# A change to a kernel

A Trainium2 kernel in Tile for eight cores. Each change is traced through the code before it is run; then its result is given, and at the end why.

## The inputs

From the reference program:

~~~python
kernel_name = 'mk_macaron_d1_jaxref_r4_378460'
~~~

The reference program's inputs, by name, type and shape, before any split over the cores:

~~~text
L0_attn_x: bfloat16 [8, 1024, 256]
L0_attn_W_attn: bfloat16 [768, 256]
L0_attn_b_attn: bfloat16 [768]
L0_attn_W_proj: bfloat16 [256, 256]
L0_attn_b_proj: bfloat16 [256]
L0_attn_rel_emb: bfloat16 [32, 16]
L0_ffn_in_proj_w: bfloat16 [768, 256]
L0_ffn_in_proj_b: bfloat16 [768]
L0_ffn_out_proj_w: bfloat16 [256, 256]
L0_ffn_out_proj_b: bfloat16 [256]
L0_ffn_ln1_g: bfloat16 [256]
L0_ffn_ln1_b: bfloat16 [256]
L0_ffn_ln2_g: bfloat16 [256]
L0_ffn_ln2_b: bfloat16 [256]
L0_ffn_wg: bfloat16 [256, 8]
L0_ffn_w1: bfloat16 [8, 256, 1024]
L0_ffn_b1: bfloat16 [8, 1024]
L0_ffn_w2: bfloat16 [8, 1024, 256]
L0_ffn_b2: bfloat16 [8, 256]
~~~

## The kernel

This version passes the check below.

~~~python
import math
from contextlib import nullcontext
import ml_dtypes
import numpy as np
import concourse.bass as bass
import concourse.tile as tile
from concourse import mybir
F32 = mybir.dt.float32
BF = mybir.dt.bfloat16
ACT = mybir.ActivationFunctionType
ALU = mybir.AluOpType
AX = mybir.AxisListType
NCH = 8
LN_EPS = 1e-5
CAP = 1024.0
LIMIT = 72.0
def input_shard_spec():
    ax = ("core_a", "core_b", "hbm")
    return {
        "L0_ffn_w1": (ax, None, None),
        "L0_ffn_b1": (ax, None),
        "L0_ffn_w2": (ax, None, None),
        "L0_ffn_b2": (ax, None),
    }
def _bf_consts():
    p = np.arange(128)
    l, i = p // 16, p % 16
    ident = np.eye(128)
    m1 = (l[:, None] == l[None, :]) & (i[:, None] < i[None, :])
    sel = l[:, None] == np.arange(8)[None, :]
    l64 = np.arange(128) % 8
    rows = (np.arange(128) < 64)[:, None]
    la = (l64[:, None] == l[None, :]) & rows
    lb = (l64[:, None] < l[None, :]) & rows
    k = np.arange(256) % 32
    mask = np.where((p[:, None] % 32) // 8 == k[None, :] // 8, 0.0, -30000.0)
    bones = p[:, None] // 16 == np.arange(8)[None, :]
    return np.concatenate([ident, m1, sel, la, lb, ident[::-1], mask, bones], axis=1).astype(ml_dtypes.bfloat16)
def _lc_table():
    l = np.arange(128) // 16
    r = np.arange(64)
    out = np.zeros((8, 64, 128))
    for c in range(8):
        out[c] = ((r % 8)[:, None] == l[None, :]) & ((r // 8) < c)[:, None]
    return out.astype(ml_dtypes.bfloat16)
def _f_consts():
    return np.broadcast_to(np.arange(8.0), (128, 8)).astype(np.float32)
def _t5_consts():
    t = np.arange(384)
    delta = t - 127
    rp = np.maximum(delta, 0).astype(np.int32)
    with np.errstate(divide="ignore"):
        lg = np.log(rp.astype(np.float32) / np.float32(16) + np.float32(1e-10)).astype(np.float32)
    large = 16 + (lg / np.float32(math.log(8)) * np.float32(16)).astype(np.int32)
    large = np.minimum(large, 31)
    bucket = np.where(rp < 16, rp, large)
    oh = (bucket[None, :] == np.arange(32)[:, None]).astype(np.float32)
    valid = np.broadcast_to((delta >= 0).astype(np.float32), (32, 384))
    return np.concatenate([oh, valid], axis=1).astype(ml_dtypes.bfloat16)
def kernel(tc, ins, outs):
    nc = tc.nc
    out = outs[0]
    with (
        tc.tile_pool(name="const", bufs=1) as cst,
        tc.tile_pool(name="big", bufs=1) as big,
        tc.tile_pool(name="work", bufs=2) as wk,
        tc.tile_pool(name="small", bufs=2) as sm,
        tc.tile_pool(name="dram", bufs=1, space=bass.MemoryType.DRAM) as dram,
        tc.tile_pool(name="ps2", bufs=2, space=bass.MemoryType.PSUM) as ps2,
        tc.tile_pool(name="ps1", bufs=3, space=bass.MemoryType.PSUM) as ps1,
        tc.tile_pool(name="psa", bufs=1, space=bass.MemoryType.PSUM) as psa,
    ):
        _body(tc, nc, ins, out, cst, big, wk, sm, dram, ps2, ps1, psa)
def _body(tc, nc, ins, out, cst, big, wk, sm, dram, ps2, ps1, psa):
    pid = nc.partition_id()
    nc.scalar.preload_act_table_set("natural_log_exp_and_others")
    x = ins["L0_attn_x"]
    def mm(dtype=F32):
        if dtype == F32:
            return ps1.tile([128, 512], F32, tag="mm", name="mm")
        return ps1.tile([128, 1024], BF, tag="mm", name="mmb")
    def sc2(name):
        return ps2.tile([128, 2, 512], F32, tag="sc", name=name)
    xall = big.tile([128, NCH, 256], BF, name="xall", tag="xall")
    xv = x[:, :, :].rearrange("l (j c i) d -> l c i j d", j=8, c=8)
    for l in range(8):
        eng = nc.sync if l % 2 == 0 else nc.scalar
        eng.dma_start(
            out=xall[16 * l : 16 * l + 16, :, :],
            in_=xv[l, bass.ds(pid, 1), :, :, :].rearrange("o i j d -> (o i) j d"),
        )
    cb = cst.tile([128, 912], BF, name="cb")
    nc.sync.dma_start(out=cb[:], in_=nc.inline_tensor(_bf_consts(), name="cbt")[:, :])
    ident = cb[:, 0:128]
    m1 = cb[:, 128:256]
    sel = cb[:, 256:264]
    la = cb[0:64, 264:392]
    lb = cb[0:64, 392:520]
    flip = cb[:, 520:648]
    maskt = cb[:, 648:904]
    bones = cb[:, 904:912]
    hm = cst.tile([128, 8, 128], BF, name="hm")
    nc.gpsimd.tensor_copy(hm[:], bones.unsqueeze(2).to_broadcast([128, 8, 128]))
    wnat = big.tile([128, 16, 256], BF, name="wnat", tag="s8a")
    nc.scalar.dma_start(out=wnat[:, 0:6, :], in_=ins["L0_ffn_in_proj_w"][:, :].rearrange("(m p) d -> p m d", p=128))
    nc.sync.dma_start(out=wnat[:, 6:8, :], in_=ins["L0_ffn_out_proj_w"][:, :].rearrange("(m p) d -> p m d", p=128))
    w12 = big.tile([128, 4096], BF, name="w12", tag="s8b")
    w1n = w12[:, 0:2048].rearrange("p (k f) -> p k f", k=2)
    w2n = w12[:, 2048:4096].rearrange("p (m d) -> p m d", m=8)
    nc.sync.dma_start(out=w1n, in_=ins["L0_ffn_w1"][0, :, :].rearrange("(k p) f -> p k f", p=128))
    nc.sync.dma_start(out=w2n, in_=ins["L0_ffn_w2"][0, :, :].rearrange("(m p) d -> p m d", p=128))
    iota8 = cst.tile([128, 8], F32, name="iota8")
    nc.sync.dma_start(out=iota8[:], in_=nc.inline_tensor(_f_consts(), name="cft")[:, :])
    lc = cst.tile([64, 128], BF, name="lc")
    lct = nc.inline_tensor(_lc_table(), name="lct")
    nc.sync.dma_start(out=lc[:], in_=lct[bass.ds(pid, 1), :, :].rearrange("o p f -> (o p) f"))
    nc.sync.dma_start(out=wnat[:, 8:14, :], in_=ins["L0_attn_W_attn"][:, :].rearrange("(m p) d -> p m d", p=128))
    nc.sync.dma_start(out=wnat[:, 14:16, :], in_=ins["L0_attn_W_proj"][:, :].rearrange("(m p) d -> p m d", p=128))
    t5 = cst.tile([32, 768], BF, name="t5")
    nc.sync.dma_start(out=t5[:], in_=nc.inline_tensor(_t5_consts(), name="t5t")[:, :])
    def colvec(ap, m, name):
        raw = cst.tile([128, m], BF, name=name + "_b")
        with nc.allow_non_contiguous_dma("bias vector"):
            nc.gpsimd.dma_start(out=raw[:], in_=ap.rearrange("(m p) -> p m", p=128))
        return raw
    def rowbc(ap, name, n=128):
        raw = cst.tile([n, 256], BF, name=name)
        nc.gpsimd.dma_start(out=raw[:], in_=ap.rearrange("(o d) -> o d", o=1).to_broadcast([n, 256]))
        return raw
    ipb_b = colvec(ins["L0_ffn_in_proj_b"][:], 6, "ipb")
    obbr = rowbc(ins["L0_ffn_out_proj_b"][:], "obbr", 1)
    g1_b = colvec(ins["L0_ffn_ln1_g"][:], 2, "g1")
    b1ln_c = colvec(ins["L0_ffn_ln1_b"][:], 2, "b1ln")
    wg_b = cst.tile([128, 2, 8], BF, name="wg_b")
    nc.gpsimd.dma_start(out=wg_b[:], in_=ins["L0_ffn_wg"][:, :].rearrange("(k p) e -> p k e", p=128))
    fb1_b = colvec(ins["L0_ffn_b1"][0, :], 8, "fb1")
    fb2 = cst.tile([1, 256], BF, name="fb2")
    nc.gpsimd.dma_start(out=fb2[:], in_=ins["L0_ffn_b2"][:, :])
    g1bc = rowbc(ins["L0_ffn_ln1_g"][:], "g1bc")
    b1bc = rowbc(ins["L0_ffn_ln1_b"][:], "b1bc")
    g2bc = rowbc(ins["L0_ffn_ln2_g"][:], "g2bc")
    b2bc = rowbc(ins["L0_ffn_ln2_b"][:], "b2bc")
    abv_b = colvec(ins["L0_attn_b_attn"][512:768], 2, "abv")
    pbbc = rowbc(ins["L0_attn_b_proj"][:], "pbbc")
    emb = cst.tile([32, 16], BF, name="emb")
    nc.gpsimd.dma_start(out=emb[:], in_=ins["L0_attn_rel_emb"][:, :])
    embT = cst.tile([128, 32], BF, name="embT")
    onec = cst.tile([128, 1], BF, name="onec")
    nc.vector.memset(onec[:], 1.0)
    qb_b = cst.tile([128, 2], BF, name="qb_b")
    nc.gpsimd.memset(qb_b[:], 0.0)
    with nc.allow_non_contiguous_dma("bias vector"):
        for j in range(NCH):
            nc.sync.dma_start(out=embT[16 * j : 16 * j + 16, :], in_=ins["L0_attn_rel_emb"][:, :].rearrange("b h -> h b"))
        nc.gpsimd.dma_start(out=qb_b[:], in_=ins["L0_attn_b_attn"][0:256].rearrange("(g p) -> p g", p=128))
    ipb = cst.tile([128, 2], F32, name="ipb")
    g1c = cst.tile([128, 2], F32, name="g1c")
    qb = cst.tile([128, 2], F32, name="qb")
    g2h, b2h = g2bc, b2bc
    wgs = cst.tile([128, 2, 8], BF, name="wgs")
    nc.gpsimd.tensor_copy(ipb[:], ipb_b[:, 0:2])
    nc.gpsimd.tensor_copy(g1c[:], g1_b[:])
    for k in range(2):
        nc.gpsimd.tensor_scalar(wgs[:, k, :], wg_b[:, k, :], g1c[:, k : k + 1], None, ALU.mult)
    nc.gpsimd.tensor_copy(qb[:], qb_b[:])
    nc.gpsimd.tensor_scalar(g2h[:], g2bc[:], 0.5, None, ALU.mult)
    nc.gpsimd.tensor_scalar(b2h[:], b2bc[:], 0.5, None, ALU.mult)
    eps = cst.tile([128, 1], F32, name="eps")
    nc.vector.memset(eps[:], LN_EPS)
    ones = cst.tile([1, 128], BF, name="ones")
    nc.vector.memset(ones[:], 1.0)
    obr = cst.tile([1, 256], BF, name="obr")
    pbb = cst.tile([128, 256], F32, name="pbb")
    def ln_stats(src, mv, j):
        st = sm.tile([128, 6], F32, tag="bst", name="bst", bufs=4)
        nc.vector.bn_stats(st[:], src)
        nc.vector.bn_aggr(mv[:, j, :], st[:])
    def ln_rstd(mv, n, name, nmr=False):
        lnv = sm.tile([128, n], F32, tag="lnv%d" % n, name="lnv", bufs=3)
        rs = sm.tile([128, n], F32, tag="rs%s%d" % (name, n), name="rs", bufs=3)
        nc.scalar.activation(lnv[:], mv[:, 0:n, 1], ACT.Ln, bias=eps[:])
        nc.scalar.activation(rs[:], lnv[:], ACT.Exp, scale=-0.5)
        if not nmr:
            return rs
        nm = sm.tile([128, n], F32, tag="nm%s%d" % (name, n), name="nm", bufs=3)
        nc.vector.scalar_tensor_tensor(nm[:], mv[:, 0:n, 0], -1.0, rs[:], ALU.mult, ALU.mult)
        return rs, nm
    def evac(eng, dst, src):
        if eng == "v":
            nc.vector.tensor_copy(dst, src)
        else:
            nc.scalar.copy(dst, src)
    ipT = big.tile([128, 2, 768], BF, name="ipT")
    owT = big.tile([128, 2, 256], BF, name="owT")
    waqk = big.tile([128, 2, 2, 256], BF, name="waqk")
    waV = big.tile([128, 2, 256], BF, name="waV")
    wpT = big.tile([128, 2, 256], BF, name="wpT")
    w1T = big.tile([128, 8, 256], BF, name="w1T", tag="s4")
    def transpose_to(dst_list, src_list):
        pt = mm(BF)
        for n, s in enumerate(src_list):
            nc.tensor.transpose(pt[:, 128 * n : 128 * n + 128], s, ident)
        for eng, dst, a, b, rr in dst_list:
            src = pt[:, 128 * a : 128 * b]
            if rr:
                src = src.rearrange(rr[0], **rr[1])
            evac(eng, dst, src)
    def prep_inproj():
        for k in range(2):
            transpose_to(
                [("v" if k else "s", ipT[:, k, :], 0, 6, None)],
                [wnat[:, m, 128 * k : 128 * k + 128] for m in range(6)],
            )
    def prep_outproj():
        transpose_to(
            [("v", owT[:].rearrange("p k d -> p (k d)"), 0, 4, None)],
            [wnat[:, 6 + m, 128 * k : 128 * k + 128] for k in range(2) for m in range(2)],
        )
        ps = mm()
        for k in range(2):
            nc.tensor.matmul(ps[0:1, 0:256], lhsT=ipb_b[:, 4 + k : 5 + k], rhs=owT[:, k, :], start=(k == 0), stop=(k == 1))
        nc.vector.tensor_tensor(obr[:], ps[0:1, 0:256], obbr[:], ALU.add)
    G = [list(range(8))]
    payload = big.tile([128, 2, 256], BF, name="payload")
    brow = big.tile([1, 256], BF, name="brow")
    wall = big.tile([128, 8, 512], BF, name="wall")
    ball = big.tile([8, 256], BF, name="ball")
    cnts = [big.tile([8, 64], BF, name="cnt%d" % f) for f in range(2)]
    cntg = [big.tile([64, 64], BF, name="cntg%d" % f) for f in range(2)]
    xs = [big.tile([128, 2, 256], BF, name="xs%d" % j, tag="xs%d" % j) for j in range(4)]
    xr = [big.tile([128, 2, 256], BF, name="xr%d" % j) for j in range(4)]
    ysn = {}
    yr = [big.tile([128, 2, 256], BF, name="yr%d" % j) for j in range(4)]
    fing = [big.tile([128, 2, 8, 256], BF, name="fing%d" % j) for j in range(4)]
    wgb = cst.tile([128, 8], F32, name="wgb")
    def prep_gate():
        ps = mm()
        for k in range(2):
            nc.tensor.matmul(ps[:, 0:8], lhsT=b1ln_c[:, k : k + 1].to_broadcast([128, 128]), rhs=wg_b[:, k, :], start=(k == 0), stop=(k == 1))
        nc.vector.tensor_copy(wgb[:], ps[:, 0:8])
    def prep_expert(cc, sem):
        for q in range(2):
            transpose_to(
                [("s" if q else "v", w1T[:, 4 * q : 4 * q + 4, :].rearrange("p m d -> p (m d)"), 0, 8, None)],
                [w1n[:, k, 128 * (4 * q + m) : 128 * (4 * q + m) + 128] for m in range(4) for k in range(2)],
            )
            yield
        wraw = big.tile([128, 2, 256], BF, name="wraw", tag="ue")
        for db in range(2):
            ps = mm()
            for m in range(8):
                nc.tensor.matmul(ps[:, 0:256], lhsT=w1T[:, m, 128 * db : 128 * db + 128], rhs=w2n[:, m, :], start=(m == 0), stop=(m == 7))
            nc.vector.tensor_scalar(payload[:, db, :], ps[:, 0:256], g1c[:, db : db + 1], None, ALU.mult)
            nc.scalar.copy(wraw[:, db, :], ps[:, 0:256])
            yield
        ps = mm()
        for k in range(2):
            nc.tensor.matmul(ps[0:1, 0:256], lhsT=b1ln_c[:, k : k + 1], rhs=wraw[:, k, :], start=(k == 0), stop=False)
        for m in range(8):
            nc.tensor.matmul(ps[0:1, 0:256], lhsT=fb1_b[:, m : m + 1], rhs=w2n[:, m, :], start=False, stop=(m == 7))
        nc.vector.tensor_tensor(brow[:], ps[0:1, 0:256], fb2[:], ALU.add)
        cc.remote_dma_broadcast_einops(wall[:], payload[:].rearrange("p k d -> p (k d)"), remote_sem=sem, repeat="R p f -> S p R f")
        n = 16
        n += cc.remote_dma_broadcast_einops(ball[:], brow[:], remote_sem=sem, repeat="R p f -> S (R p) f")
        cc.wait_inc(sem, n, acquire=[wall[:], ball[:]])
        yield
    def prep_attn():
        transpose_to(
            [("s" if w else "v", waqk[:, w].rearrange("p k d -> p (k d)"), 4 * w, 4 * w + 4, None) for w in range(2)],
            [wnat[:, 8 + 2 * w + m, 128 * k : 128 * k + 128] for w in range(2) for k in range(2) for m in range(2)],
        )
        yield
        transpose_to(
            [("v", waV[:].rearrange("p k d -> p (k d)"), 0, 4, None), ("s", wpT[:].rearrange("p k d -> p (k d)"), 4, 8, None)],
            [wnat[:, 12 + 2 * w + m, 128 * k : 128 * k + 128] for w in range(2) for k in range(2) for m in range(2)],
        )
        yield
        ps = mm()
        for k in range(2):
            nc.tensor.matmul(ps[:, 0:256], lhsT=abv_b[:, k : k + 1].to_broadcast([128, 128]), rhs=wpT[:, k, :], start=(k == 0), stop=(k == 1))
        nc.vector.tensor_tensor(pbb[:], ps[:, 0:256], pbbc[:], ALU.add)
        yield
    etab = big.tile([128, 16, 256], BF, name="etab")
    def prep_t5():
        ps = mm()
        nc.tensor.matmul(ps[0:16, 0:384], lhsT=emb[:], rhs=t5[:, 0:384], start=True, stop=True)
        ne31 = sm.tile([16, 1], F32, tag="ne31", name="ne31")
        nc.vector.tensor_scalar(ne31[:], embT[0:16, 31:32], -1.0, None, ALU.mult)
        fe = wk.tile([16, 384], F32, tag="r", name="fe", bufs=3)
        nc.scalar.activation(fe[:], ps[0:16, 0:384], ACT.Exp, bias=ne31[:])
        fb = wk.tile([16, 384], BF, tag="pr", name="fb", bufs=3)
        nc.vector.tensor_tensor(fb[:], fe[:], t5[0:16, 384:768], ALU.mult)
        fd = dram.tile([16, 384], BF, name="fd")
        nc.sync.dma_start(out=fd[:], in_=fb[:])
        base = fd[:]
        src = bass.AP(tensor=base.tensor, offset=base.offset, ap=[[1, 128], [384, 16], [1, 256]])
        nc.sync.dma_start(out=etab[:], in_=src)
        safe_limit()
        yield
    class State:
        pass
    def ffn_state(f):
        S = State()
        S.f = f
        S.ps, S.last = {}, {}
        S.mT = {}
        S.ohd = dram.tile([8, 1024], BF, name="ohd%d" % f)
        S.y1r = big.tile([128, NCH, 256], BF, name="y1r", tag="y1r")
        S.y1T = big.tile([128, NCH, 2, 128], BF, name="y1T", tag="y1T")
        S.oh = big.tile([128, 8, 8], BF, name="oh", tag="oh")
        S.gv = big.tile([128, 8], F32, name="gv", tag="gv")
        S.lg = big.tile([128, 8, 8], F32, name="lg", tag="lg")
        S.idx = big.tile([128, 8, 8], mybir.dt.uint32, name="idx", tag="idx")
        S.mx = big.tile([128, 8, 8], F32, name="mx", tag="mx")
        S.ohT = big.tile([8, 1024], BF, name="ohT", tag="ohT")
        return S
    def ffn_a(S, p, xin, pre=None):
        js = [2 * p, 2 * p + 1]
        j0 = 2 * p
        hs = slice(j0, j0 + 2)
        def bank(name):
            return sc2(name)[:, 0, :] if S.f == 0 else mm()
        mv = sm.tile([128, 2, 2], F32, tag="mv0", name="mv0", bufs=3)
        for a, j in enumerate(js):
            if pre:
                pre(j)
            ln_stats(xin[j], mv, a)
        rs = ln_rstd(mv, 2, "0")
        yield
        xn = wk.tile([128, 2, 256], BF, tag="xn", name="xn", bufs=4)
        for a, j in enumerate(js):
            nc.vector.tensor_scalar(xn[:, a, :], xin[j], mv[:, a, 0:1], rs[:, a : a + 1], ALU.subtract, ALU.mult)
        pt = mm(BF)
        for a in range(2):
            for k in range(2):
                nc.tensor.transpose(pt[:, 256 * a + 128 * k : 256 * a + 128 * k + 128], xn[:, a, 128 * k : 128 * k + 128], ident)
        xnT = wk.tile([128, 2, 2, 128], BF, tag="xnT", name="xnT", bufs=3)
        nc.scalar.copy(
            xnT[:].rearrange("p a k (i l) -> p (a k) l i", l=8),
            pt[:, 0:512].rearrange("p (c l i) -> p c l i", l=8, i=16),
        )
        yield
        qk = wk.tile([128, 4, 256], BF, tag="qk", name="qk", bufs=3)
        for w in range(2):
            ps = mm()
            for m in range(2):
                for k in range(2):
                    nc.tensor.matmul(
                        ps[:, 256 * m : 256 * m + 256], lhsT=ipT[:, k, 256 * w + 128 * m : 256 * w + 128 * m + 128], rhs=xnT[:, :, k, :], start=(k == 0), stop=(k == 1)
                    )
            if w == 0:
                for m in range(2):
                    nc.scalar.activation(qk[:, m, :], ps[:, 256 * m : 256 * m + 256], ACT.Identity, bias=ipb[:, m : m + 1])
            else:
                nc.vector.tensor_copy(qk[:, 2:4, :].rearrange("p m t -> p (m t)"), ps[:])
        yield
        v = wk.tile([128, 2, 256], BF, tag="v", name="v", bufs=4)
        ps = mm()
        for a in range(2):
            for k in range(2):
                nc.tensor.matmul(ps[:, 256 * a : 256 * a + 256], lhsT=xnT[:, a, k, :], rhs=ipT[:, k, 512:768], start=(k == 0), stop=(k == 1))
        nc.scalar.copy(v[:].rearrange("p a d -> p (a d)"), ps[:])
        yield
        smax = sm.tile([128, 2, 4], F32, tag="smax", name="smax", bufs=3)
        s_sb = wk.tile([128, 2, 4, 32], F32, tag="s_sb", name="s_sb", bufs=3)
        for par in range(2):
            sc = bank("sc")
            nc.tensor.matmul(sc[:, 0:128], lhsT=ident, rhs=maskt[:, 0:128], start=True, stop=False, skip_group_check=True)
            for a in range(2):
                for hp in range(2):
                    for b in range(4):
                        c0 = 128 * a + 32 * b
                        nc.tensor.matmul(
                            sc[32 * b : 32 * b + 32, 64 * a + 32 * hp : 64 * a + 32 * hp + 32],
                            lhsT=qk[64 * par : 64 * par + 64, hp, c0 : c0 + 32],
                            rhs=qk[64 * par : 64 * par + 64, 2 + hp, c0 : c0 + 32],
                            start=False,
                            stop=True,
                            skip_group_check=True,
                        )
            scv = sc[:, 0:128].rearrange("p (g k) -> p g k", k=32)
            nc.vector.tensor_reduce(smax[:, par, :], scv, AX.X, ALU.max)
            nc.vector.tensor_tensor(s_sb[:, par], scv, smax[:, par, :].unsqueeze(2).to_broadcast([128, 4, 32]), ALU.subtract)
        yield
        pr = wk.tile([128, 8, 32], BF, tag="pr", name="pr", bufs=3)
        nc.scalar.activation(pr[:].rearrange("p g k -> p (g k)"), s_sb[:].rearrange("p r g k -> p (r g k)"), ACT.Exp, scale=0.125)
        ssum = sm.tile([128, 8], F32, tag="ssum", name="ssum", bufs=3)
        nc.vector.tensor_reduce(ssum[:], pr[:], AX.X, ALU.add)
        nc.vector.reciprocal(ssum[:], ssum[:])
        nc.vector.tensor_tensor(pr[:], pr[:], ssum[:].unsqueeze(2).to_broadcast([128, 8, 32]), ALU.mult)
        pT = wk.tile([128, 256], BF, tag="pT", name="pT", bufs=3)
        nc.vector.transpose(pT[:], pr[:].rearrange("p g k -> p (g k)"))
        yield
        oTs = wk.tile([128, 4, 128], BF, tag="oTs", name="oTs", bufs=3)
        for b in range(4):
            oT = bank("oT")
            for par in range(2):
                for a in range(2):
                    for hp in range(2):
                        h = 2 * hp + par
                        nc.tensor.matmul(
                            oT[64 * par : 64 * par + 64, 64 * a + 32 * hp : 64 * a + 32 * hp + 32],
                            lhsT=v[32 * b : 32 * b + 32, a, 64 * h : 64 * h + 64],
                            rhs=pT[32 * b : 32 * b + 32, 32 * (4 * par + 2 * a + hp) : 32 * (4 * par + 2 * a + hp) + 32],
                            start=True,
                            stop=True,
                            tile_position=(32 * b, 64 * par),
                        )
            src = oT[:, 0:128].rearrange("p (g i l) -> p g l i", g=4, i=4)
            dst = oTs[:].rearrange("p g (l i) -> p g l i", l=8)[:, :, :, 4 * b : 4 * b + 4]
            evac("v" if b % 2 else "s", dst, src)
            if b == 1:
                yield
        yield
        mv1 = sm.tile([128, 2, 2], F32, tag="mv1", name="mv1", bufs=3)
        if S.f == 0:
            r = wk.tile([128, 2, 256], F32, tag="r", name="r", bufs=3)
        rp = bank("r") if S.f == 0 else mm()[:]
        for a in range(2):
            ra = rp[:, 256 * a : 256 * a + 256]
            nc.tensor.matmul(ra, lhsT=ident, rhs=xn[:, a, :], start=True, stop=False)
            nc.tensor.matmul(ra, lhsT=ones[:], rhs=obr[:], start=False, stop=False)
            for hp in range(2):
                nc.tensor.matmul(ra, lhsT=oTs[:, 2 * a + hp, :], rhs=owT[:, hp, :], start=False, stop=(hp == 1))
        if S.f == 0:
            nc.scalar.copy(r[:].rearrange("p a d -> p (a d)"), rp)
        else:
            r = rp.rearrange("p (a d) -> p a d", a=2)
        for a in range(2):
            ln_stats(r[:, a, :], mv1, a)
        rs1 = ln_rstd(mv1, 2, "1")
        yield
        yn = wk.tile([128, 2, 256], BF, tag="v", name="yn", bufs=4)
        for a in range(2):
            nc.vector.tensor_scalar(yn[:, a, :], r[:, a, :], mv1[:, a, 0:1], rs1[:, a : a + 1], ALU.subtract, ALU.mult)
        pt = mm(BF)
        for a in range(2):
            for k in range(2):
                nc.tensor.transpose(pt[:, 256 * a + 128 * k : 256 * a + 128 * k + 128], yn[:, a, 128 * k : 128 * k + 128], ident)
        evac("v" if S.f else "s", S.y1T[:, hs].rearrange("p a k t -> p (a k t)"), pt[:, 0:512])
        yv = S.y1r[:, hs, :]
        nc.gpsimd.tensor_tensor(yv, yn[:], g1bc[:].unsqueeze(1).to_broadcast([128, 2, 256]), ALU.mult)
        nc.gpsimd.tensor_tensor(yv, yv, b1bc[:].unsqueeze(1).to_broadcast([128, 2, 256]), ALU.add)
        yield
        ps = mm()
        for a, j in enumerate(js):
            for k in range(2):
                nc.tensor.matmul(ps[:, 8 * a : 8 * a + 8], lhsT=S.y1T[:, j, k, :], rhs=wgs[:, k, :], start=(k == 0), stop=(k == 1))
        nc.vector.tensor_tensor(S.lg[:, hs, :], ps[:, 0:16].rearrange("p (a e) -> p a e", e=8), wgb[:].unsqueeze(1).to_broadcast([128, 2, 8]), ALU.add)
        for j in js:
            nc.vector.max_with_indices(S.mx[:, j, :], S.idx[:, j, :], S.lg[:, j, :])
        nc.vector.tensor_tensor(S.oh[:, hs, :], iota8[:].unsqueeze(1).to_broadcast([128, 2, 8]), S.idx[:, hs, 0:1].to_broadcast([128, 2, 8]), ALU.is_equal)
        pt = mm(BF)
        for a, j in enumerate(js):
            nc.tensor.transpose(pt[0:8, 128 * a : 128 * a + 128], S.oh[:, j, :], ident)
        nc.vector.tensor_copy(S.ohT[:, 128 * j0 : 128 * j0 + 256], pt[0:8, 0:256])
        if p < 3:
            nc.sync.dma_start(out=S.ohd[:, 128 * j0 : 128 * j0 + 256], in_=S.ohT[:, 128 * j0 : 128 * j0 + 256])
        dl = sm.tile([128, 2, 8], F32, tag="dl", name="dl")
        nc.vector.tensor_tensor(dl[:], S.lg[:, hs, :], S.mx[:, hs, 0:1].to_broadcast([128, 2, 8]), ALU.subtract)
        nc.scalar.activation(dl[:], dl[:], ACT.Exp)
        nc.vector.tensor_reduce(S.gv[:, hs], dl[:], AX.X, ALU.add)
        nc.vector.reciprocal(S.gv[:, hs], S.gv[:, hs])
        yield
    def counts_send(S, f, cc, cnt_sem):
        ps = mm()
        ohf = S.oh[:].rearrange("p j e -> p (j e)")
        nc.tensor.matmul(ps[0:8, 0:64], lhsT=sel, rhs=ohf, start=True, stop=True)
        nc.vector.tensor_copy(cnts[f][:], ps[0:8, 0:64])
        n = cc.remote_dma_broadcast_einops(cntg[f][:], cnts[f][:], remote_sem=cnt_sem, repeat="R p f -> S (R p) f")
        cc.wait_inc(cnt_sem, n, acquire=[cntg[f][:]])
    def counts_recv(S, f):
        ohf = S.oh[:].rearrange("p j e -> p (j e)")
        ps = mm()
        lo = ps[:, 0:64]
        cg = cntg[f]
        mms = [(m1, ohf, lo), (lc[:], cg[:], lo)]
        for s in range(1, 8):
            mms.append((la, cg[:, 0 : 64 - 8 * s], ps[:, 8 * s : 64]))
        for jp in range(8):
            mms.append((lb, cg[:, 8 * jp : 8 * jp + 8].unsqueeze(1).to_broadcast([64, 8, 8]), lo.rearrange("p (j e) -> p j e", e=8)))
        for n_, (l_, r_, o_) in enumerate(mms):
            nc.tensor.matmul(o_, lhsT=l_, rhs=r_, start=(n_ == 0), stop=(n_ == len(mms) - 1), skip_group_check=True)
        kp = sm.tile([128, 8, 8], F32, tag="kp", name="kp")
        nc.vector.scalar_tensor_tensor(kp[:], lo.rearrange("p (j e) -> p j e", e=8), CAP, S.oh[:], ALU.is_lt, ALU.mult)
        S.gk = big.tile([128, 8], F32, name="gk", tag="gk")
        nc.vector.tensor_reduce(S.gk[:], kp[:], AX.X, ALU.add)
        nc.vector.tensor_tensor(S.gk[:], S.gk[:], S.gv[:], ALU.mult)
    def ffn_moe(S, j):
        xm = wk.tile([128, 2, 8, 128], BF, tag="xm", name="xm", bufs=3)
        if j < 6:
            if j % 2 == 0:
                S.mT[j // 2] = mp = wk.tile([128, 8, 256], BF, tag="mT", name="mT")
                base = S.ohd[:]
                src = bass.AP(tensor=base.tensor, offset=base.offset + 128 * j, ap=[[0, 128], [1024, 8], [1, 256]])
                nc.sync.dma_start(out=mp[:], in_=src)
            mT = S.mT[j // 2][:, :, 128 * (j % 2) : 128 * (j % 2) + 128]
        else:
            if j == 6:
                S.mT[3] = wk.tile([128, 8, 256], BF, tag="mT", name="mT")
            mT = S.mT[3][:, :, 128 * (j - 6) : 128 * (j - 5)]
            for q in range(2):
                ps = mm()
                for e in range(4):
                    nc.tensor.matmul(ps[:, 128 * e : 128 * e + 128], lhsT=ident[0:8, 4 * q + e : 4 * q + e + 1].to_broadcast([8, 128]), rhs=S.ohT[:, 128 * j : 128 * j + 128], start=True, stop=True)
                nc.scalar.copy(mT[:, 4 * q : 4 * q + 4, :], ps[:].rearrange("p (e t) -> p e t", e=4))
        for k in range(2):
            nc.vector.tensor_tensor(xm[:, k, :, :], S.y1T[:, j, k, :].unsqueeze(1).to_broadcast([128, 8, 128]), mT, ALU.mult)
        yield
        if j % 2 == 0:
            S.bank = sc2("me")
        ps = S.bank[:, 0, 256 * (j % 2) : 256 * (j % 2) + 256]
        n = 0
        for e in range(8):
            for k in range(2):
                nc.tensor.matmul(ps[:, 0:256], lhsT=xm[:, k, e, :], rhs=wall[:, e, 256 * k : 256 * k + 256], start=(n == 0), stop=False)
                n += 1
        S.last[j] = nc.tensor.matmul(ps[:, 0:256], lhsT=S.ohT[:, 128 * j : 128 * j + 128], rhs=ball[:], start=False, stop=True)
        S.ps[j] = ps[:, 0:256]
        yield
    def ffn_b1(S, j, mv, a):
        r2 = wk.tile([128, 256], F32, tag="r2", name="r2", bufs=4)
        nc.vector.scalar_tensor_tensor(r2[:], S.ps[j], S.gk[:, j : j + 1], S.y1r[:, j, :], ALU.mult, ALU.add)
        ln_stats(r2[:], mv, a)
        return r2
    def ffn_b2(r2, mv, rs, a):
        z = wk.tile([128, 256], BF, tag="z", name="z")
        rs, nm = rs
        nc.scalar.activation(z[:], r2[:], ACT.Identity, bias=nm[:, a : a + 1], scale=rs[:, a : a + 1])
        nc.vector.tensor_tensor(z[:], z[:], g2h[:], ALU.mult)
        return z
    D = State()
    D.o, D.near, D.av, D.score = {}, {}, {}, {}
    nrm = cst.tile([128, 2, 128], BF, name="nrm")
    thr = cst.tile([128, 1], F32, name="thr")
    flag = cst.tile([128, 1], mybir.dt.int32, name="flag")
    def safe_limit():
        d = sm.tile([128, 32], F32, tag="emd", name="emd", bufs=1)
        rg = sm.tile([128, 2], F32, tag="emr", name="emr", bufs=1)
        nc.vector.tensor_tensor(d[:], embT[:], embT[:, 31:32].to_broadcast([128, 32]), ALU.subtract)
        nc.vector.tensor_reduce(rg[:, 0:1], d[:], AX.X, ALU.max)
        nc.vector.tensor_reduce(rg[:, 1:2], d[:], AX.X, ALU.min)
        nc.vector.scalar_tensor_tensor(rg[:, 0:1], rg[:, 1:2], -1.0, rg[:, 0:1], ALU.mult, ALU.max)
        nc.vector.tensor_scalar(rg[:, 0:1], rg[:, 0:1], -4.0, 4.0 * LIMIT, ALU.mult, ALU.add)
        nc.vector.tensor_scalar(rg[:, 0:1], rg[:, 0:1], 0.0, None, ALU.max)
        nc.vector.tensor_tensor(thr[:], rg[:, 0:1], rg[:, 0:1], ALU.mult)
    def safe_check():
        pt = mm(BF)
        for s in range(2):
            nc.tensor.transpose(pt[:, 128 * s : 128 * s + 128], nrm[:, s, :], ident)
        m2 = sm.tile([128, 2], F32, tag="m2", name="m2", bufs=1)
        nc.vector.tensor_reduce(m2[:], pt[:, 0:256].rearrange("p (s t) -> p s t", s=2), AX.X, ALU.max)
        nc.vector.tensor_tensor(m2[:, 0:1], m2[:, 0:1], m2[:, 1:2], ALU.mult)
        ok = sm.tile([128, 1], BF, tag="ok", name="ok", bufs=1)
        nc.vector.tensor_tensor(ok[:], m2[:, 0:1], thr[:], ALU.is_le)
        ps = mm()
        nc.tensor.matmul(ps[:, 0:1], lhsT=ok[:].to_broadcast([128, 128]), rhs=onec[:], start=True, stop=True)
        nc.vector.tensor_scalar(flag[:], ps[:, 0:1], 127.5, None, ALU.is_lt)
    def slow_attention(rv):
        kT, qT, vv, osl = D.kT, D.qT, D.vv, D.osl
        with tc.If(rv > 0):
            ps = mm()
            nc.tensor.matmul(ps[0:16, 0:384], lhsT=emb[:], rhs=t5[:, 0:384], start=True, stop=True)
            t1 = wk.tile([128, 1024], F32, tag="xm", name="sl1", bufs=3)
            fl, neg = t1[0:16, 0:384], t1[0:16, 384:768]
            nc.vector.tensor_scalar(fl, ps[0:16, 0:384], embT[0:16, 31:32], None, ALU.subtract)
            nc.vector.tensor_tensor(fl, fl, t5[0:16, 384:768], ALU.mult)
            nc.vector.tensor_scalar(neg, t5[0:16, 384:768], 1.0, 30000.0, ALU.subtract, ALU.mult)
            nc.vector.tensor_tensor(fl, fl, neg, ALU.add)
            fld = dram.tile([16, 384], F32, name="fld")
            nc.sync.dma_start(out=fld[:], in_=fl)
            ltd = dram.tile([16, 128, 256], F32, name="ltd")
            b = fld[:]
            src = bass.AP(tensor=b.tensor, offset=b.offset, ap=[[384, 16], [1, 128], [1, 256]])
            nc.sync.dma_start(out=ltd[:], in_=src)
            with tc.For_i(0, 2) as g:
                with tc.For_i(0, 8) as r:
                    lt = wk.tile([128, 1024], F32, tag="xm", name="lt", bufs=3)
                    nc.sync.dma_start(
                        out=lt[:, 0:256], in_=ltd[:].rearrange("(g r) p x -> g r p x", r=8)[bass.ds(g, 1), bass.ds(r, 1), :, :].rearrange("o q p x -> (o q p) x")
                    )
                    kq = wk.tile([128, 2, 8, 128], BF, tag="mT", name="slkq")
                    nc.vector.tensor_tensor(
                        kq[:, 0],
                        qT[:, bass.ds(g, 1), :].rearrange("p o (j t) -> p (o j) t", t=128),
                        hm[:, bass.ds(r, 1), :].to_broadcast([128, 8, 128]),
                        ALU.mult,
                    )
                    nc.vector.tensor_copy(kq[:, 1], kT[:, bass.ds(g, 1), :].rearrange("p o (j t) -> p (o j) t", t=128))
                    qg = kq[:, 0].rearrange("p a b -> p (a b)")
                    kg = kq[:, 1].rearrange("p a b -> p (a b)")
                    for j in range(NCH):
                        L = 128 * (j + 1)
                        sc = sc2("ssl")
                        scf = sc[:].rearrange("p a b -> p (a b)")
                        for c0 in range(0, L, 512):
                            c1 = min(L, c0 + 512)
                            nc.tensor.matmul(
                                scf[:, c0:c1],
                                lhsT=qg[:, 128 * j : 128 * j + 128],
                                rhs=kg[:, c0:c1],
                                start=True,
                                stop=True,
                            )
                        s = wk.tile([128, 1024], F32, tag="xm", name="sls", bufs=3)
                        for kb in range(j + 1):
                            w = slice(128 * kb, 128 * kb + 128)
                            if kb >= j - 1:
                                x0 = 128 * (j - kb)
                                nc.vector.scalar_tensor_tensor(s[:, w], scf[:, w], 0.25, lt[:, x0 : x0 + 128], ALU.mult, ALU.add)
                            else:
                                nc.vector.tensor_scalar(s[:, w], scf[:, w], 0.25, None, ALU.mult)
                        mx = sm.tile([128, 1], F32, tag="slm", name="slm")
                        nc.vector.tensor_reduce(mx[:], s[:, 0:L], AX.X, ALU.max)
                        nc.vector.tensor_scalar(mx[:], mx[:], -1.0, None, ALU.mult)
                        p = wk.tile([128, 8, 128], BF, tag="p", name="slp", bufs=4)
                        pf = p[:].rearrange("p a b -> p (a b)")
                        nc.scalar.activation(pf[:, 0:L], s[:, 0:L], ACT.Exp, bias=mx[:])
                        pt = mm(BF)
                        for kb in range(j + 1):
                            nc.tensor.transpose(pt[:, 128 * kb : 128 * kb + 128], p[:, kb, :], ident)
                        pq = wk.tile([128, 8, 128], BF, tag="p", name="slq", bufs=4)
                        nc.vector.tensor_copy(pq[:].rearrange("p a b -> p (a b)")[:, 0:L], pt[:, 0:L])
                        ps = mm()
                        vg = vv[:].rearrange("p j (g r) d -> p j g r d", r=8)
                        for kb in range(j + 1):
                            nc.tensor.matmul(ps[:, 0:17], lhsT=pq[:, kb, :], rhs=vg[:, kb, bass.ds(g, 1), bass.ds(r, 1), :].rearrange("p o q d -> p (o q d)"), start=(kb == 0), stop=(kb == j))
                        rc = sm.tile([128, 1], F32, tag="slr", name="slr")
                        nc.vector.reciprocal(rc[:], ps[:, 16:17])
                        og = osl[:].rearrange("p j (g r d) -> p j g r d", g=2, r=8)
                        nc.vector.tensor_scalar(og[:, j, bass.ds(g, 1), bass.ds(r, 1), :].rearrange("p o q d -> p (o q d)"), ps[:, 0:16], rc[:], None, ALU.mult)
    def attn_in(p, pin=None):
        kT, qT, vv = D.kT, D.qT, D.vv
        pt = mm(BF)
        with tc.issue_after(pin.ins) if pin else nullcontext():
            for w, idn in ((0, ident), (1, flip)):
                for k in range(2):
                    for a in range(2):
                        n = 4 * w + 2 * k + a
                        nc.tensor.matmul(
                            pt[:, 128 * n : 128 * n + 128],
                            lhsT=xr[p][:, a, 128 * k : 128 * k + 128],
                            rhs=idn,
                            is_transpose=True,
                            start=True,
                            stop=True,
                        )
        xT = wk.tile([128, 2, 2, 256], BF, tag="xT", name="xT")
        for w in range(2):
            nc.vector.tensor_copy(xT[:, w].rearrange("p k t -> p (k t)"), pt[:, 512 * w : 512 * w + 512])
        tj = slice(256 * p, 256 * p + 256)
        for w in range(2):
            ps = mm()
            for g in range(2):
                for k in range(2):
                    nc.tensor.matmul(
                        ps[:, 256 * g : 256 * g + 256],
                        lhsT=waqk[:, w, k, 128 * g : 128 * g + 128],
                        rhs=xT[:, w, k, :],
                        start=(k == 0),
                        stop=(k == 1),
                    )
            pv = ps[:].rearrange("p (g t) -> p g t", g=2)
            if w == 0:
                nc.vector.tensor_tensor(qT[:, :, tj], pv, qb[:].unsqueeze(2).to_broadcast([128, 2, 256]), ALU.add)
            else:
                nc.scalar.copy(kT[:, :, tj], pv)
        ps = mm()
        for a in range(2):
            for k in range(2):
                nc.tensor.matmul(ps[:, 256 * a : 256 * a + 256], lhsT=xT[:, 1, k, 128 * a : 128 * a + 128], rhs=waV[:, k, :], start=(k == 0), stop=(k == 1))
        nc.vector.tensor_copy(vv[:, 2 * p : 2 * p + 2, :, 0:16], ps[:].rearrange("p (a h d) -> p a h d", a=2, d=16))
    def norms(p):
        ps = mm()
        sq = wk.tile([128, 2, 2, 256], BF, tag="sq", name="sq", bufs=1)
        tj = slice(256 * p, 256 * p + 256)
        for s, dst in ((0, D.qT), (1, D.kT)):
            nc.gpsimd.tensor_tensor(sq[:, s], dst[:, :, tj], dst[:, :, tj], ALU.mult)
            for a in range(2):
                for g in range(2):
                    c = 32 * s + 16 * a + 8 * g
                    nc.tensor.matmul(ps[:, c : c + 8], lhsT=sq[:, s, g, 128 * a : 128 * a + 128], rhs=bones, start=True, stop=True)
        nc.vector.tensor_copy(nrm[:, 0, 32 * p : 32 * p + 32], ps[:, 0:32])
        for j in (2 * p, 2 * p + 1):
            c = 32 + 16 * (j % 2)
            if j == 0:
                nc.vector.tensor_copy(nrm[:, 1, 0:16], ps[:, c : c + 16])
            else:
                nc.vector.tensor_tensor(nrm[:, 1, 16 * j : 16 * j + 16], nrm[:, 1, 16 * j - 16 : 16 * j], ps[:, c : c + 16], ALU.max)
    def attn(j):
        kT, qT, vv = D.kT, D.qT, D.vv
        avt = psa.tile([128, 512], F32, tag="av", name="av")
        D.av[j] = avt
        av = avt[:, 0:272].rearrange("p (h d) -> p h d", d=17)
        first = [True]
        def weighted(kb, g, pm):
            for r in range(8):
                h = 8 * g + r
                nc.tensor.matmul(
                    av[:, h, :],
                    lhsT=pm[:, r, :],
                    rhs=vv[:, kb, h, :],
                    start=first[0],
                    stop=(kb == j),
                    skip_group_check=True,
                )
                first[0] = False
        qz = wk.tile([128, 2, 8, 128], BF, tag="qz", name="qz")
        for g in range(2):
            nc.vector.tensor_tensor(qz[:, g], qT[:, g, 128 * j : 128 * j + 128].unsqueeze(1).to_broadcast([128, 8, 128]), hm[:], ALU.mult)
        pend = []
        for kb in range(j, -1, -1):
            for g in range(2):
                sc = sc2("sca")
                for b in range(2):
                    D.score[j] = nc.tensor.matmul(
                        sc[:, b, :],
                        lhsT=kT[:, g, 128 * kb : 128 * kb + 128],
                        rhs=qz[:, g, 4 * b : 4 * b + 4, :].rearrange("p r t -> p (r t)"),
                        start=True,
                        stop=True,
                    )
                p = wk.tile([128, 8, 128], BF, tag="p", name="p", bufs=4)
                nc.scalar.activation(p[:].rearrange("p g t -> p (g t)"), sc[:].rearrange("p a b -> p (a b)"), ACT.Exp, scale=0.25)
                if kb >= j - 1:
                    x0 = 0 if kb == j else 128
                    D.near[j] = nc.vector.tensor_tensor(p[:], p[:], etab[:, 8 * g : 8 * g + 8, x0 : x0 + 128], ALU.mult)
                pend.append((kb, g, p))
                if len(pend) > 2:
                    weighted(*pend.pop(0))
                yield
        for t in pend:
            weighted(*t)
        rec = sm.tile([128, 16], F32, tag="rec", name="rec")
        nc.vector.reciprocal(rec[:], av[:, :, 16])
        D.o[j] = o = wk.tile([128, 16, 16], BF, tag="o", name="o", bufs=4)
        nc.vector.tensor_tensor(o[:], av[:, :, 0:16], rec[:].unsqueeze(2).to_broadcast([128, 16, 16]), ALU.mult)
        yield
    def attn_out(j, avt=None):
        of = D.o[j][:].rearrange("p h d -> p (h d)")
        if j % 2 == 0:
            ysn[j // 2] = wk.tile([128, 2, 256], BF, tag="ys", name="ys")
        nc.vector.copy_predicated(of, flag[:].to_broadcast([128, 256]), D.osl[:, j, :])
        if avt is None:
            avt = mm()
        for k in range(2):
            nc.tensor.matmul(avt[:, 128 * k : 128 * k + 128], lhsT=of[:, 128 * k : 128 * k + 128], rhs=ident, start=True, stop=True)
        oT2 = wk.tile([128, 2, 128], BF, tag="oT2", name="oT2")
        nc.vector.tensor_copy(oT2[:].rearrange("p k t -> p (k t)"), avt[:, 0:256])
        for k in range(2):
            nc.tensor.matmul(avt[:, 256:512], lhsT=oT2[:, k, :], rhs=wpT[:, k, :], start=(k == 0), stop=(k == 1))
        nc.vector.tensor_tensor(ysn[j // 2][:, j % 2, :], avt[:, 256:512], pbb[:], ALU.add)
        yield
    def run(*lanes):
        live = [tuple(l) + (1,) * (3 - len(l)) for l in lanes]
        t = 0
        while live:
            for lane in list(live):
                if t >= lane[1] and (t - lane[1]) % lane[2] == 0:
                    try:
                        next(lane[0])
                    except StopIteration:
                        live.remove(lane)
            t += 1
    def chain(*gens):
        for g in gens:
            yield from g
    so = [wall[:], ball[:], cntg[0][:], cntg[1][:]]
    so += [t[:] for t in xr] + [t[:] for t in yr] + [t[:] for t in fing]
    E = mybir.EngineType
    with tc.collective(replica_groups=G, shared_outs=so, sems=19) as cc:
        sems = list(cc.sems)
        sem_w, sem_c, sem_x, sem_y, sem_f = sems[0], sems[1:3], sems[3:7], sems[7:11], sems[11:19]
        S1 = ffn_state(0)
        xin1 = [xall[:, j, :] for j in range(NCH)]
        def prep0():
            prep_outproj()
            yield
            prep_gate()
            yield
        aa = [ffn_a(S1, p, xin1) for p in range(4)]
        next(aa[0])
        prep_inproj()
        run((aa[0], 0), (aa[1], 2), (aa[2], 4), (aa[3], 6), (chain(prep0(), prep_expert(cc, sem_w), prep_attn(), prep_t5()), 0))
        counts_send(S1, 0, cc, sem_c[0])
        x1 = big.tile([128, NCH, 256], F32, name="x1", tag="s8a")
        nc.gpsimd.tensor_tensor(x1[:], xall[:], b2h[:].unsqueeze(1).to_broadcast([128, NCH, 256]), ALU.add)
        kq = big.tile([128, 2, 2, 1024], BF, name="kq", tag="s8b")
        D.qT, D.kT = kq[:, 0], kq[:, 1]
        D.vv = big.tile([128, NCH, 16, 17], BF, name="vv", tag="s4")
        nc.gpsimd.memset(D.vv[:, :, :, 16:17], 1.0)
        osl = big.tile([128, NCH, 256], BF, name="osl", tag="xall")
        nc.gpsimd.memset(osl[:], 0.0)
        D.osl = osl
        def ffn1_pair(p):
            js = [2 * p, 2 * p + 1]
            mv = sm.tile([128, 2, 2], F32, tag="mv2", name="mv2")
            r2s = []
            ms = [ffn_moe(S1, j) for j in js]
            for m in ms:
                next(m)
            yield
            next(ms[0])
            next(ms[1])
            if p == 0:
                counts_recv(S1, 0)
            for a, j in enumerate(js):
                r2s.append(ffn_b1(S1, j, mv, a))
                yield
            rs = ln_rstd(mv, 2, "2", True)
            yield
            mv3 = sm.tile([128, 2, 2], F32, tag="mv3", name="mv3")
            for a, j in enumerate(js):
                z = ffn_b2(r2s[a], mv, rs, a)
                nc.vector.tensor_tensor(x1[:, j, :], z[:], x1[:, j, :], ALU.add)
                ln_stats(x1[:, j, :], mv3, a)
            rs, nm = ln_rstd(mv3, 2, "3", True)
            yield
            for a, j in enumerate(js):
                nc.scalar.activation(xs[p][:, a, :], x1[:, j, :], ACT.Identity, bias=nm[:, a : a + 1], scale=rs[:, a : a + 1])
            n = cc.remote_dma_broadcast_einops(xr[p][:].rearrange("p a d -> p (a d)"), xs[p][:].rearrange("p a d -> p (a d)"), remote_sem=sem_x[p], rearrange="R (S p) f -> S (R p) f")
            cc.wait_inc(sem_x[p], n, acquire=[xr[p][:]])
            yield
        def attn_send(p):
            n = cc.remote_dma_broadcast_einops(yr[p][:].rearrange("p a d -> p (a d)"), ysn[p][:].rearrange("p a d -> p (a d)"), remote_sem=sem_y[p], rearrange="R (S p) f -> S (R p) f")
            cc.wait_inc(sem_y[p], n, acquire=[yr[p][:]])
        def attn_pair(p):
            for j in (2 * p, 2 * p + 1):
                yield from attn(j)
                yield from attn_out(j, D.av[j] if j == 7 else None)
            attn_send(p)
            yield
        def ret(ps_):
            for p in ps_:
                for a in range(2):
                    j = 2 * p + a
                    nc.vector.tensor_tensor(x1[:, j, :], x1[:, j, :], yr[p][:, a, :], ALU.add)
            yield
        def tail_bias(js):
            for j in js:
                nc.gpsimd.tensor_tensor(x1[:, j, :], x1[:, j, :], b2h[:], ALU.add)
            yield
        xin2 = [x1[:, j, :] for j in range(NCH)]
        S2 = ffn_state(1)
        def add_y(j):
            nc.vector.tensor_tensor(x1[:, j, :], x1[:, j, :], yr[j // 2][:, j % 2, :], ALU.add)
        def a2(p):
            yield from ffn_a(S2, p, xin2, add_y)
            yield from tail_bias([2 * p, 2 * p + 1])
        def idle(n):
            for _ in range(n):
                yield
        def finish():
            safe_check()
            yield
        run(*[(ffn1_pair(p), 3 * p) for p in range(4)])
        attn_in(0, S1.last[7])
        for j in range(4):
            g = attn(j)
            next(g)
            if j:
                attn_in(j, D.score[j])
                norms(j - 1)
                if j == 3:
                    norms(3)
                    safe_check()
            run((g, 0))
        rv = nc.values_load(flag[0:1, 0:1], min_val=0, max_val=1)
        slow_attention(rv)
        for j in range(4):
            run((attn_out(j), 0))
            if j % 2:
                attn_send(j // 2)
        run((chain(attn_pair(2), attn_pair(3)), 0), (a2(0), 3, 2), (a2(1), 30, 2))
        run((a2(2), 0), (a2(3), 5), (chain(ffn_moe(S2, 0), ffn_moe(S2, 1)), 2))
        counts_send(S2, 1, cc, sem_c[1])
        fin = [big.tile([128, 2, 256], BF, name="fin%d" % p, tag="xs%d" % p) for p in range(4)]
        def ffn2_pair(p):
            js = [2 * p, 2 * p + 1]
            if p:
                ms = [ffn_moe(S2, j) for j in js]
                next(ms[0])
                next(ms[1])
                next(ms[0])
                next(ms[1])
            yield
            mv = sm.tile([128, 2, 2], F32, tag="mv2", name="mv2")
            r2s = [ffn_b1(S2, j, mv, a) for a, j in enumerate(js)]
            rs = ln_rstd(mv, 2, "2", True)
            yield
            for a, j in enumerate(js):
                z = ffn_b2(r2s[a], mv, rs, a)
                nc.vector.tensor_tensor(fin[p][:, a, :], z[:], x1[:, j, :], ALU.add)
                n = cc.remote_dma_broadcast_einops(fing[p][:, a], fin[p][:, a, :], remote_sem=sem_f[j], repeat="R p f -> S p R f")
                cc.wait_inc(sem_f[j], n, acquire=[fing[p][:, a]])
            for l in range(8):
                nc.sync.dma_start(
                    out=out[l, 256 * p : 256 * p + 256, :].rearrange("(c i) d -> i c d", i=16),
                    in_=fing[p][16 * l : 16 * l + 16].rearrange("p j c d -> p (j c) d"),
                )
            yield
        gens = [ffn2_pair(p) for p in range(4)]
        next(gens[0])
        next(gens[1])
        counts_recv(S2, 1)
        next(gens[0])
        for p in range(4):
            if p + 2 < 4:
                next(gens[p + 2])
            if p + 1 < 4:
                next(gens[p + 1])
            next(gens[p])
~~~

## The check

Each version is built for the chip and then run in the instruction-level simulator with its race detector on. The run must end, and the outputs must be finite and agree with the reference within bounds. A version can fail by a data race, a semaphore race, a deadlock, NaN or inf, wrong values, a read of memory that it has not written, or a refusal by the build. The simulator fills memory that was never written with NaN and refuses most reads of bytes that still belong to an earlier tile. Tile gives a tile its slot at its first write; tiles of one tag take their slots in the order in which the code first writes them, while other ready work may be reordered; a deadlock over slots is found when the kernel is built.

## Change 1, to the kernel above

~~~diff
--- before.py
+++ after.py
@@ -5,6 +5,7 @@
 import concourse.bass as bass
 import concourse.tile as tile
 from concourse import mybir
+from concourse.libnrt import PhysicalAddress, get_dma_mask_from_physical, logical_to_physical_core_id
 F32 = mybir.dt.float32
 BF = mybir.dt.bfloat16
 ACT = mybir.ActivationFunctionType
@@ -81,6 +82,9 @@
         return ps1.tile([128, 1024], BF, tag="mm", name="mmb")
     def sc2(name):
         return ps2.tile([128, 2, 512], F32, tag="sc", name=name)
+    fing = [big.tile([128, 2, 8, 256], BF, name="fing%d" % j) for j in range(4)]
+    for j in range(4):
+        nc.vector.memset(fing[j][:], 0.0)
     xall = big.tile([128, NCH, 256], BF, name="xall", tag="xall")
     xv = x[:, :, :].rearrange("l (j c i) d -> l c i j d", j=8, c=8)
     for l in range(8):
@@ -231,7 +235,6 @@
     xr = [big.tile([128, 2, 256], BF, name="xr%d" % j) for j in range(4)]
     ysn = {}
     yr = [big.tile([128, 2, 256], BF, name="yr%d" % j) for j in range(4)]
-    fing = [big.tile([128, 2, 8, 256], BF, name="fing%d" % j) for j in range(4)]
     wgb = cst.tile([128, 8], F32, name="wgb")
     def prep_gate():
         ps = mm()
@@ -891,14 +894,25 @@
             for a, j in enumerate(js):
                 z = ffn_b2(r2s[a], mv, rs, a)
                 nc.vector.tensor_tensor(fin[p][:, a, :], z[:], x1[:, j, :], ALU.add)
-                n = cc.remote_dma_broadcast_einops(fing[p][:, a], fin[p][:, a, :], remote_sem=sem_f[j], repeat="R p f -> S p R f")
-                cc.wait_inc(sem_f[j], n, acquire=[fing[p][:, a]])
+            yield
+        def collect(ps_):
+            for arm in tc.SwitchCoreId([mybir.EngineType.Pool], n=128):
+                rank = arm.logical % 8
+                chip = arm.logical - rank
+                phys = [logical_to_physical_core_id(chip + r, arm.node_id_4) for r in range(8)]
+                masks = [get_dma_mask_from_physical(q, phys[0]) for q in phys]
+                dst = PhysicalAddress.from_phys(phys[0])
+                for p in ps_:
+                    for a in range(2):
+                        cc.remote_dma(fing[p][:, a, rank, :], fin[p][:, a, :], remote_sem=sem_f[p], pid=dst.pnc, routing_id=arm.pa.rid, dma_engine_mask=masks[rank])
+                    if rank == 0:
+                        cc.wait_inc(sem_f[p], 2 * sum(m.bit_count() for m in masks), acquire=[fing[p][:]])
+        def store(p):
             for l in range(8):
                 nc.sync.dma_start(
                     out=out[l, 256 * p : 256 * p + 256, :].rearrange("(c i) d -> i c d", i=16),
                     in_=fing[p][16 * l : 16 * l + 16].rearrange("p j c d -> p (j c) d"),
                 )
-            yield
         gens = [ffn2_pair(p) for p in range(4)]
         next(gens[0])
         next(gens[1])
@@ -910,3 +924,6 @@
             if p + 1 < 4:
                 next(gens[p + 1])
             next(gens[p])
+        collect(range(4))
+        for p in range(4):
+            store(p)
~~~

### Trace

1. The hunks in order.
   - Imports: `PhysicalAddress`, `get_dma_mask_from_physical` and `logical_to_physical_core_id` are added.
   - `fing` moves to the top of `_body` and gains four `nc.vector.memset(fing[j][:], 0.0)`. Its shape, pool and names are unchanged.
   - The old `fing` line is removed.
   - `ffn2_pair` loses its per-`j` broadcast and `wait_inc`, and its stores. One `yield` stays after the loop over `js`.
   - `collect(ps_)` is new: a switch over core id on Pool, with `cc.remote_dma` into `fing[p][:, a, rank, :]`, semaphore `sem_f[p]`, and a wait in the rank 0 arm.
   - `store(p)` holds the old eight stores.
   - The end calls `collect(range(4))`, then `store(0)` to `store(3)`.

2. Does the moved allocation cost space? Each `fing` tile is 2*8*256*2 = 8192 bytes per partition, four of them 32 KiB, in `big` with `bufs=1` and the same tags as before. Only the place of the first write changes. No tag is shared with another tile, so no slot order changes, and the total stays the same.

3. Is the memset legal and ordered? It is a VectorE write of bf16 into SBUF, 4096 elements per partition. The Trainium skill prices a memset at one cycle per element, about 4.3 us each at 0.96 GHz, so the four delay early VectorE work and no more. `fing` still appears in `so` through `[t[:] for t in fing]`, after the memsets in program order. The question is whether a peer's write can land before core 0's zeros. The list is passed as `shared_outs` to `tc.collective`, which opens after the memsets, and the write into core 0 is issued only after a peer has received gathered counts and other data. Those exchanges include core 0's own `counts_send`, although that alone does not order a memset on its VectorE queue. VectorE is strict FIFO, and core 0's `cnts[f]` copy is on that same queue, many instructions after the memsets. A peer holding core 0's counts therefore follows the zeros, which closes this.

4. Do the generator steps still match? `ffn2_pair` has three yields: after the optional expert work, after `ln_rstd`, and at the end.
   - `gens[0]`: one `next` at the start, one after `counts_recv(S2, 1)`, and a third at `p = 0`.
   - `gens[1]`: one at the start, one at `p = 0`, a third at `p = 1`.
   - `gens[2]`: trips `p = 0`, `1`, `2`.
   - `gens[3]`: `next(gens[p + 2])` at `p = 1`, then `p = 2`, then `p = 3`.

   Each reaches the line `nc.vector.tensor_tensor(fin[p][:, a, :], ...)` for both `a`, so all four `fin` tiles are fully written before `collect`. No StopIteration is raised.

5. Does anything overwrite `fin` before the late send? `fin[p]` has tag `xs%d` with one slot; its previous tile `xs[p]` was read by the x exchange in `ffn1_pair`. No later tile takes those tags. The sends read 512 bytes per partition from completed VectorE results, and the dependency is between named tiles.

6. Destination indices. For `arm.logical` = 0, `rank` = 0 and `chip` = 0; the core writes `fing[p][:, a, 0, :]`. For 3, `rank` = 3 and the slice is `[:, a, 3, :]`. For 127, `rank` = 7 and `chip` = 120. The source is `[128, 256]` and the destination is `[128, 256]`. The old pattern `"R p f -> S p R f"` placed source R in the same slot. Within one receiving core the eight slices are disjoint, so the incoming writes do not overlap.

7. Who receives? `dst = PhysicalAddress.from_phys(phys[0])` and `pid=dst.pnc`. Every arm targets the rank 0 core of its chip. Cores 1 to 7 receive nothing in `fing`. The old einops had `S` in the destination, so every core received all eight slices; the new code leaves ranks 1 to 7 with the zeros of the memset.

8. Semaphore count. Each source sends two DMAs per `p`, and the wait is `2 * sum(m.bit_count() for m in masks)`. In `prep_expert` a whole broadcast from eight sources adds `n = 16`, two increments per source, but that call takes no mask. With two-bit masks the sum here would be 16 and the wait 32, being 8 sources * 2 halves * 2 engines. The formula takes its count from the same masks as the sends, so no constant can disagree, provided that one increment comes per engine in the mask. The printed lines do not show how the call counts.

9. Could different increments meet the wait? `sem_f[p]` takes only the 16 DMAs of pair `p`, and the wait asks for the full total. The Trainium skill warns that two DMAs sharing a semaphore make an intermediate count ambiguous; here only the complete count is waited for, so all writes have landed. `sem_f[4]` to `sem_f[7]` go unused, which removes both their increments and their waits.

10. Can the switch deadlock? Rank 0 issues its sends for `p` = 0 and then waits for that pair; the other ranks have no wait in their arms. Rank 0's wait depends on seven peers whose sends depend on S2 counts, already exchanged. No peer needs anything from rank 0 after that. No cycle appears. `routing_id=arm.pa.rid` uses the sender's address while the pid is the destination's; the lines for these names are left out, so nothing is concluded from it.

11. Do the stores on rank 0 follow arrival? `acquire=[fing[p][:]]` names the whole tile, and `store` is written after `collect`, so its reads depend on the acquire. On ranks 1 to 7 the stores read bytes that the memset wrote, so no NaN and no unwritten read arises.

12. What do the stores put in `out` on ranks 1 to 7? `store(p)` is outside the switch and runs on every core. For `l` = 0, `in_=fing[p][0:16]` holds zeros, and so for `l` = 7. All of `out[l, 256*p : 256*p+256, :]` becomes 0.0 on seven cores. The old code wrote the full result on every core. Nothing in the printed kernel declares the output as owned by rank 0, and `input_shard_spec` covers only inputs. Whether the comparison takes every core's copy or only the first is not printed.

13. Weighing. Space, yields, slices, semaphore totals and the zero fill all close, and the code would be right on rank 0. The change that does not close is the output of ranks 1 to 7, which is finite and certainly zero on every schedule. If all copies are compared, values are wrong. If only rank 0's copy is read, the version passes, with the late gather into `fing` as its riskiest access, closed by the rank 0 `wait_inc`. The deliberate zero fill leaves that second reading quite possible. The forecast is wrong values, with moderate confidence.

Verdict before the run: it gives wrong values (chance of passing: 45 in 100).

### Result

The version passed the check.

## Why change 1 passed

A near version read memory that it had not written, or went out of bounds:

~~~text
concourse.bass_interp.WorkerFailure: Worker process crashed during simulation: 2 (exit code 1), 3 (exit code 1), 4 (exit code 1), 5 (exit code 1), 6 (exit code 1), 7 (exit code 1), 8 (exit code 1)
Worker 2 raised RuntimeError: Attempt to read data for sbuf tensor fing0_237 (id: 65) accessed memory that's uninitialized
(The other workers' errors are in this exception's `raised`, and on stderr.)
~~~

From that version to this one:

~~~diff
--- before.py
+++ after.py
@@ -83,4 +83,7 @@
     def sc2(name):
         return ps2.tile([128, 2, 512], F32, tag="sc", name=name)
+    fing = [big.tile([128, 2, 8, 256], BF, name="fing%d" % j) for j in range(4)]
+    for j in range(4):
+        nc.vector.memset(fing[j][:], 0.0)
     xall = big.tile([128, NCH, 256], BF, name="xall", tag="xall")
     xv = x[:, :, :].rearrange("l (j c i) d -> l c i j d", j=8, c=8)
@@ -233,5 +236,4 @@
     ysn = {}
     yr = [big.tile([128, 2, 256], BF, name="yr%d" % j) for j in range(4)]
-    fing = [big.tile([128, 2, 8, 256], BF, name="fing%d" % j) for j in range(4)]
     wgb = cst.tile([128, 8], F32, name="wgb")
     def prep_gate():
~~~

The riskiest read is in `store(p)`. It stands outside the switch, so all eight cores read all of `fing[p]`, although every arm sends to `phys[0]` and only rank 0 receives slices.

What keeps ranks 1 to 7 legal is `nc.vector.memset(fing[j][:], 0.0)`, which writes each whole tile on every core. The near version lacks it: workers 2 to 8 crashed, and the one error printed, worker 2's, names "sbuf tensor fing0_237 ... uninitialized", the first tile stored. Worker 1 is not listed, likely rank 0, whose eight slices cover the tile.

On rank 0, `cc.wait_inc(sem_f[p], ..., acquire=[fing[p][:]])` announces the count, and the later store reads wait for it. The total `2 * sum(m.bit_count() for m in masks)` would be 32 if each of the eight masks had two bits; the masks are not printed. A dependent after the join waits for the largest arm's total, and the other arms are padded to it.

Ranks 1 to 7 then store zeros. The pass implies that the comparison did not hold those copies to the reference; that rests on the result, since the printed code does not say which copies are compared. The rule deciding the near failure comes from its message: in the simulator a DMA store may not read unwritten SBUF.

On a chip. No chip run of this version is shown, and a pass in the simulator leaves that open.

The trace in hindsight. Step 13 went wrong: "The forecast is wrong values". Step 12 had shown that the comparison's choice of copies is not printed, yet the verdict leaned on all eight being compared. The printed design pointed the other way: `dst = PhysicalAddress.from_phys(phys[0])`, a wait only under `if rank == 0`, and a zero fill whose sole use on the other ranks is to make their stores readable. Together these fit an output read from rank 0.

Step 10 is also false where rank 0 "then waits for that pair". `cc.wait_inc` executes nothing by default; it makes later accesses to the acquired tile wait, and rank 0's next sends read `fin`, so it could not hold them. Its conclusion of no deadlock stands.

Step 3 rests too much on "strict FIFO": it takes the code's order for the queue's order, although Tile may reorder other ready work. The chain through `cnts[f]`, the gathered counts and `fin` remains a fair argument, but the memset's place ahead of the `cnts[f]` copy in the queue was not separately shown. Step 11 was right and matches the near message.

To carry over. When an all-core gather becomes a gather to one core, check that every core still running the store has written the whole buffer, and settle separately which core's output is compared before calling the others' zeros a failure.
